# A change to a kernel

A Trainium2 kernel in Tile. Each change is traced through the code before it is run; then its result is given, and at the end why.

## The inputs

From the reference program:

~~~python
kernel_name = 'mk_gnn_preln_d1_gnn_r16_673c24'
~~~

The reference program's inputs, by name, type and shape:

~~~text
x: float32 [1024, 512]
src: int32 [16384]
dst: int32 [16384]
L0_gnn_cond: float32 [16, 256, 512]
L0_gnn_bn_w: float32 [512]
L0_gnn_bn_b: float32 [512]
L0_gnn_gcn_in_w: float32 [512, 512]
L0_gnn_gcn_in_b: float32 [512]
L0_gnn_gcn_out_w: float32 [512, 512]
L0_gnn_gcn_out_b: float32 [512]
L0_gnn_Wq: float32 [4, 512, 512]
L0_gnn_Wk: float32 [4, 512, 512]
L0_gnn_Wv: float32 [4, 512, 512]
L0_gnn_Wo: float32 [4, 512, 512]
L0_gnn_ln2_w: float32 [4, 512]
L0_gnn_ln2_b: float32 [4, 512]
L0_gnn_ln3_w: float32 [4, 512]
L0_gnn_ln3_b: float32 [4, 512]
L0_gnn_geglu_w: float32 [4, 512, 4096]
L0_gnn_geglu_b: float32 [4, 4096]
L0_gnn_ffo_w: float32 [4, 2048, 512]
L0_gnn_ffo_b: float32 [4, 512]
~~~

## The kernel

This version passes the check below. Parts that the changes do not touch are left out, as marked.

~~~python
from contextlib import ExitStack
import concourse.bass as bass
import concourse.tile as tile
from concourse import mybir
from concourse.masks import make_identity
from concourse._compat import with_exitstack
F32 = mybir.dt.float32
F16 = mybir.dt.float16
BF16 = mybir.dt.bfloat16
I32 = mybir.dt.int32
AF = mybir.ActivationFunctionType
OP = mybir.AluOpType
AX = mybir.AxisListType
P = 128
EPS = 1e-5
RSQRT_SEED = float(0x5F3759DF)
@with_exitstack
def gnn_kernel(
    ctx: ExitStack,
    tc: tile.TileContext,
    x: bass.AP,
    src: bass.AP,
# ... lines 23 to 43 left out
):
    nc = tc.nc
    N, D = x.shape
    E = src.shape[0]
    BS, M, DC = cond.shape
    L = Wq.shape[0]
    DFF = ffo_w.shape[1]
    H = 8
    DH = D // H
    NB = N // P
    KC = D // P
    HP = H // 2
    ET = E // P
    NPG = N // BS
    NG = NB
    R = DFF // D
    MB = M // P
    assert (D, DC, DH, NPG) == (512, 512, 64, 64) and M == 256
    const = ctx.enter_context(tc.tile_pool(name="const", bufs=1))
    slots = ctx.enter_context(tc.tile_pool(name="slots", bufs=36))
    work = ctx.enter_context(tc.tile_pool(name="work", bufs=10))
    hpool = ctx.enter_context(tc.tile_pool(name="hpool", bufs=1))
    rows = ctx.enter_context(tc.tile_pool(name="rows", bufs=2))
    small = ctx.enter_context(tc.tile_pool(name="small", bufs=4))
    dram = ctx.enter_context(tc.tile_pool(name="dram", bufs=1, space=bass.MemoryType.DRAM))
    psum = ctx.enter_context(tc.tile_pool(name="psum", bufs=8, space=bass.MemoryType.PSUM))
    def bank(name):
        return psum.tile([P, 512], F32, tag="bank", name=name)
    def t512(name, dtype=F32):
        return work.tile([P, 512], dtype, tag="t512", name=name)
    def slot(name):
        return slots.tile([P, 2, 512], F32, tag="slot", name=name)
    def slots_of(n, name):
        return [slot(f"{name}_{i}") for i in range(n)]
    def load_w(w2d, name):
        w = slots_of(2, name)
        for i in range(2):
            nc.sync.dma_start(
                w[i], w2d[2 * i * P:2 * (i + 1) * P, :].rearrange("(k p) f -> p k f", p=P)
            )
        return w
    def load_row(vec, offset, name):
        t = rows.tile([P, D], F32, tag="row", name=name)
        nc.sync.dma_start(
            t, bass.AP(tensor=vec.tensor, offset=vec.offset + offset, ap=[[0, P], [1, D]])
        )
        return t
    def four(t):
        return t.rearrange("p (a b) -> p a b", a=4)
    def rsqrt(var, name, eps=0.0):
        k = var.shape[1]
        def t(n, dtype=F32):
            return small.tile([P, k], dtype, tag=f"rs_{n}{k}", name=f"{n}_{name}",
                              bufs=4 if k == 1 else 2)
        v = t("v")
        nc.vector.tensor_scalar(v, var, float(eps), None, OP.add)
        half = t("half", I32)
        nc.vector.tensor_scalar(half, v.bitcast(I32), 1, None, OP.logical_shift_right)
        y = t("y")
        nc.vector.tensor_scalar(y.bitcast(I32), half, -1.0, RSQRT_SEED, OP.mult, OP.add)
        for i in range(3):
            a = t("a")
            nc.vector.scalar_tensor_tensor(a, y, -0.5, v, OP.mult, OP.mult)
            b = t("b")
            nc.vector.tensor_tensor(b, a, y, OP.mult)
            y2 = t("y")
            nc.vector.scalar_tensor_tensor(y2, b, 1.5, y, OP.add, OP.mult)
            y = y2
        return y
    def moments(xts, name):
        n = len(xts)
        mv = small.tile([P, 2 * n], F32, tag=f"mv{n}", name=f"mv_{name}", bufs=2)
        for i, xt in enumerate(xts):
            st = small.tile([P, 6], F32, tag="st", name=f"st_{name}_{i}")
            nc.vector.bn_stats(st, xt)
            nc.vector.bn_aggr(mv[:, 2 * i:2 * i + 2], st)
        return mv, rsqrt(mv.rearrange("p (n c) -> p n c", c=2)[:, :, 1], name, EPS)
    def scaled(xts, mv, rstd, name):
        xns = []
        for i, xt in enumerate(xts):
            xn = t512(f"xn_{name}_{i}")
            nc.vector.tensor_scalar(xn, xt, mv[:, 2 * i:2 * i + 1], rstd[:, i:i + 1],
                                    OP.subtract, OP.mult)
            xns.append(xn)
        return xns
    def normalised(xts, name):
        return scaled(xts, *moments(xts, name), name)
    def transposed(t, name):
        pt = bank(f"tr_{name}")
        for k in range(4):
            nc.tensor.transpose(pt[:, k * P:(k + 1) * P], t[:, k * P:(k + 1) * P], ident)
        return pt
    ident = const.tile([P, P], F32, name="ident")
    make_identity(nc, ident)
    ones = const.tile([P, 1], F32, name="ones")
    nc.vector.memset(ones, 1.0)
    cols = const.tile([P, 4 * L * KC + 2 * KC], F32, name="cols")
    gcols = const.tile([P, L * 2 * DFF // P], F32, name="gcols")
    dinv = const.tile([P, NB], F32, name="dinv")
    c_dram = dram.tile([NB, P, N], F32, name="c_dram")
    LN2W, LN2B, LN3W, LN3B = (i * L * KC for i in range(4))
    BNW = 4 * L * KC
    BNB = BNW + KC
    hall = hpool.tile([P, NB, D], F32, name="hall")
    h = [hall[:, nb, :] for nb in range(NB)]
    cond_dram = dram.tile([NG, P, 7 * 512], F32, name="cond_dram")
    def sums_of_b(t, b11, b12, b21, b22, t1, t2, t4, t_last=None):
        t.tensor_tensor(t1, b12, b11, OP.subtract)
        t.tensor_tensor(b12, b22, b12, OP.subtract)
        t.tensor_tensor(t2, b22, t1, OP.subtract)
        (t_last or t).tensor_tensor(t4, b21, t2, OP.subtract)
    def sums_of_a(t, a11, a12, a21, a22, s1, s2, s4):
        t.tensor_tensor(s1, a21, a22, OP.add)
        t.tensor_tensor(a21, a11, a21, OP.subtract)
        t.tensor_tensor(s2, s1, a11, OP.subtract)
        t.tensor_tensor(s4, a12, s2, OP.subtract)
    def halves_of(t):
        return t.rearrange("p (a b) -> p a b", a=2)
    def cond_blocks(t):
        b = [halves_of(t[i][:, j, :]) for i in range(4) for j in range(2)]
        return [b[0], b[1], b[3], b[6], b[4], b[5], b[2]]
    def prepare_cond(g):
        t = slots_of(4, f"ct_0_{g}")
        tiles = raw_conds.pop(g)
        for i, ctile in enumerate(tiles):
            pt = transposed(ctile, f"cond_{g}_{i}")
            r0 = (i % MB) * P
            to = t[i // MB].rearrange("p a (b c) -> p a b c", b=2)[:, :, :, r0:r0 + P]
            of = pt.rearrange("p (a b c) -> p a b c", a=2, b=2)
            if i % 2:
                nc.vector.tensor_copy(to, of)
            else:
                nc.scalar.copy(to, of)
        b = [t[i][:, j, :] for i in range(4) for j in range(2)]
        sums_of_b(nc.gpsimd, b[0], b[2], b[1], b[3], b[4], b[5], b[6])
        unsaved.append((g, t))
        return cond_blocks(t)
    unsaved, raw_conds = [], {}
    def fetch_cond(g):
        if g < NG:
            raw_conds[g] = [t512(f"cond_{g}_{i}") for i in range(2 * MB)]
            for i, ctile in enumerate(raw_conds[g]):
                nc.sync.dma_start(
                    ctile, cond[2 * g + i // MB, (i % MB) * P:(i % MB + 1) * P, :]
                )
    def save_conds():
        while unsaved:
            g, t = unsaved.pop()
            for i in range(4):
                to = cond_dram[g][:, 1024 * i:min(1024 * (i + 1), 3584)]
                nc.sync.dma_start(to, t[i].rearrange("p a b -> p (a b)")[:, :to.shape[1]])
    def load_cond(l, g):
        t = slots_of(4, f"ct_{l}_{g}")
        for i in range(4):
            of = cond_dram[g][:, 1024 * i:min(1024 * (i + 1), 3584)]
            nc.sync.dma_start(t[i].rearrange("p a b -> p (a b)")[:, :of.shape[1]], of)
        return cond_blocks(t)
    def next_cond(l, g):
        if g < NG:
            conds[l, g] = load_cond(l, g) if l else prepare_cond(g)
    conds = {}
    graph = ExitStack()
    gp = graph.enter_context(tc.tile_pool(name="graph", bufs=1))
    edges_i = gp.tile([ET, 2, P], I32, name="edges_i")
    nc.sync.dma_start(edges_i[:, 0, :], src.rearrange("(t p) -> t p", p=P))
    nc.scalar.dma_start(edges_i[:, 1, :], dst.rearrange("(t p) -> t p", p=P))
    xs = slots_of(NB // 2, "x")
    xb = [xs[nb // 2][:, nb % 2, :] for nb in range(NB)]
    for nb in range(NB):
        (nc.scalar if nb % 2 else nc.sync).dma_start(xb[nb], x[nb * P:(nb + 1) * P, :])
    w_in = load_w(gcn_in_w, "w_in")
    ids_f = slot("ids_f").rearrange("p a b -> p (a b)")
    nc.gpsimd.iota(ids_f, pattern=[[1, N]], base=0, channel_multiplier=0,
                   allow_small_or_imprecise_dtypes=True)
    ids = gp.tile([P, N], F16, name="ids")
    tid = gp.tile([P, 1], I32, name="tid")
    nc.gpsimd.iota(tid, pattern=[[0, 1]], base=0, channel_multiplier=1)
    n_cols = cols.shape[1]
    prow = gp.tile([n_cols, P], F32, name="prow")
    at = 0
# ... lines 224 to 229 left out
    grow = gp.tile([P, P], F32, name="grow")
    nc.gpsimd.dma_start(grow, geglu_b.rearrange("l (c p) -> (l c) p", p=P))
    WIN = 48
    AHEAD = (WIN - N // ET) // 2
    first_of = [min(max(t * (N // ET) - AHEAD, 0), N - WIN) for t in range(ET)]
    edges_f = gp.tile([ET, 3, P], F32, name="edges_f")
    nc.vector.tensor_copy(edges_f[:, 2, :], edges_i[:, 1, :])
    first = gp.tile([P, 2], F32, name="first")
# ... lines 238 to 240 left out
    part_i = gp.tile([ET, 2, P], I32, name="part_i")
    nc.vector.tensor_scalar(part_i[:, 0, :], edges_i[:, 0, :], P - 1, None, OP.bitwise_and)
    nc.vector.tensor_scalar(part_i[:, 1, :], edges_i[:, 0, :], 7, None, OP.logical_shift_right)
    high = gp.tile([ET, P], F32, name="high")
# ... lines 245 to 249 left out
    ends = gp.tile([P, 2], F32, name="ends")
    nc.vector.tensor_reduce(ends[:, 0:1], edges_f[:, 2, :], AX.X, OP.min)
    nc.vector.tensor_reduce(ends[:, 1:2], edges_f[:, 2, :], AX.X, OP.max)
    outside = gp.tile([P, 2], F32, name="outside")
    nc.vector.tensor_tensor(outside[:, 0:1], ends[:, 0:1], first[:, 0:1], OP.is_lt)
    nc.vector.tensor_tensor(outside[:, 1:2], ends[:, 1:2], first[:, 1:2], OP.is_ge)
    pe = bank("edges")
    for i in range(2):
        nc.tensor.transpose(pe[:, i * P:(i + 1) * P], edges_f[:, i, :], ident)
    pout = bank("outside")
    nc.tensor.matmul(pout[:1, :2], ones, outside, start=True, stop=True)
    pc = bank("pc")
    nc.tensor.transpose(pc[:, :n_cols], prow, ident[:n_cols, :n_cols])
    pg = bank("pg")
    nc.tensor.transpose(pg[:, :P], grow, ident)
    edges_t = gp.tile([P, 2, ET], F32, name="edges_t")
    nc.scalar.copy(edges_t, pe[:, :2 * P].rearrange("p (a b) -> p a b", a=2))
    low_t, key_t = edges_t[:, 0, :], edges_t[:, 1, :]
    n_out = gp.tile([1, 2], F32, name="n_out")
    nc.vector.tensor_copy(n_out, pout[:1, :2])
    total_out = gp.tile([1, 1], I32, name="total_out")
    nc.vector.tensor_tensor(total_out, n_out[:, 0:1], n_out[:, 1:2], OP.add)
    nc.scalar.copy(cols, pc[:, :n_cols])
    nc.scalar.copy(gcols, pg[:, :P])
    nc.scalar.copy(ids, ids_f)
    unsorted = nc.values_load(total_out, min_val=0, max_val=2 * P)
    h0T = [slots_of(2, f"h0T{i}") for i in range(2)]
    for i in range(2):
        blocks = range(4 * i, 4 * i + 4)
        for nb, xn in zip(blocks, normalised([xb[nb] for nb in blocks], f"x{i}")):
            pt = transposed(xn, f"x{nb}")
            c0 = (nb % 4) * P
            for k in range(2):
                nc.scalar.activation(h0T[i][k][:, :, c0:c0 + P], four(pt)[:, 2 * k:2 * k + 2, :],
                                     AF.Relu)
    bmv = small.tile([P, KC, 2], F32, tag="bmv", name="bmv", bufs=1)
    bst = small.tile([P, KC, 2, 6], F32, tag="bst", name="bst", bufs=1)
# ... lines 287 to 291 left out
    bvar = small.tile([P, KC], F32, tag="bvar", name="bvar", bufs=1)
    nc.vector.tensor_copy(bvar, bmv[:, :, 1])
    brs = rsqrt(bvar, "bn", EPS)
    bscale, bmean, bshift = (small.tile([P, KC], F32, tag=f"{n}", name=f"{n}", bufs=1)
                             for n in ("bscale", "bmean", "bshift"))
    nc.vector.tensor_tensor(bscale, brs, cols[:, BNW:BNW + KC], OP.mult)
    nc.vector.tensor_tensor(bmean, bmv[:, :, 0], bscale, OP.mult)
    nc.vector.tensor_tensor(bshift, cols[:, BNB:BNB + KC], bmean, OP.subtract)
    for i in range(2):
        for k in range(KC):
            hk = h0T[i][k // 2][:, k % 2, :]
            if k % 2:
                nc.vector.tensor_scalar(hk, hk, bscale[:, k:k + 1], bshift[:, k:k + 1],
                                        OP.mult, OP.add)
            else:
                nc.scalar.activation(hk, hk, AF.Identity, bias=bshift[:, k:k + 1],
                                     scale=bscale[:, k:k + 1])
    def project_block(nb, hT, w, name, hs, scale=None):
        ph = bank(f"hw_{name}_{nb}")
        c0 = (nb % 4) * P
        for k in range(KC):
            nc.tensor.matmul(ph, hT[nb // 4][k // 2][:, k % 2, c0:c0 + P],
                             w[k // 2][:, k % 2, :], start=(k == 0), stop=(k == KC - 1))
        if scale is None:
            nc.scalar.copy(hs[nb], ph)
        else:
            nc.vector.tensor_scalar(hs[nb], ph, scale[:, nb:nb + 1], None, OP.mult)
    def rows_of(name):
        pairs = slots_of(NB // 2, name)
        return [pairs[nb // 2][:, nb % 2, :] for nb in range(NB)]
    C = slots_of(NB, "c")
    by_source = [c.rearrange("p a (s n) -> p (a s) n", n=P) for c in C]
    sums_t = slot("sums_t").rearrange("p a b -> p (a b)")
    def sum_sources(d):
        nc.vector.tensor_reduce(sums_t[:, d * P:(d + 1) * P],
                                by_source[d].rearrange("p s n -> p n s"), AX.X, OP.add)
    def low_hot(t, name):
        hot = gp.tile([P, P], BF16, tag="low", name=name, bufs=6)
        nc.vector.tensor_scalar(hot, ids[:, :P], low_t[:, t:t + 1], None, OP.is_equal)
        return hot
    def touched(t):
        f = first_of[t]
        return range(f // P, (f + WIN - 1) // P + 1)
    acc = {}
    def count(t):
        low = low_hot(t, f"lo_{t}")
        hot = gp.tile([P, NB, WIN], BF16, tag="hot", name=f"hot_{t}", bufs=6)
        nc.vector.tensor_scalar(hot.rearrange("p s n -> p (s n)"), ids[:, :NB * WIN],
                                key_t[:, t:t + 1], None, OP.is_equal)
        for d in touched(t):
            begun = d in acc
            if not begun:
                acc[d] = [bank(f"cs_{d}_{i}") for i in range(2)]
            done = t + 1 == ET or d not in touched(t + 1)
            n0, n1 = max(first_of[t], d * P), min(first_of[t] + WIN, (d + 1) * P)
            for i in range(2):
                nc.tensor.matmul(
                    acc[d][i].rearrange("p (s n) -> p s n", n=P)[:, :, n0 - d * P:n1 - d * P],
                    low, hot[:, 4 * i:4 * i + 4, n0 - first_of[t]:n1 - first_of[t]],
                    start=not begun, stop=done, skip_group_check=True)
                if done:
                    nc.scalar.copy(C[d][:, i, :], acc[d][i])
            if done:
                sum_sources(d)
    def count_any():
        pe = bank("edges_any")
        for i, of in enumerate((edges_f[:, 2, :], high)):
            nc.tensor.transpose(pe[:, i * P:(i + 1) * P], of, ident)
        both = slot("both")[:, :, :ET]
        nc.vector.tensor_copy(both, pe[:, :2 * P].rearrange("p (a b) -> p a b", a=2))
        masks = slot("masks").rearrange("p a (s t) -> p (a s) t", t=ET)
        for s in range(NB):
            nc.vector.tensor_scalar(masks[:, s, :], both[:, 1, :], float(s), None, OP.is_equal)
        for half in range(2):
            of = [bank(f"ca_{half}_{s}") for s in range(NB)]
            for t in range(ET):
                low = low_hot(t, f"la_{half}_{t}")
                for s in range(NB):
                    hot = gp.tile([P, 512], BF16, tag="hot", name=f"ha_{half}_{t}_{s}", bufs=6)
                    nc.vector.tensor_scalar(hot, ids[:, half * 512:(half + 1) * 512],
                                            both[:, 0, t:t + 1], masks[:, s, t:t + 1],
                                            OP.is_equal, OP.mult)
                    nc.tensor.matmul(of[s], low, hot, start=(t == 0), stop=(t == ET - 1))
            for s in range(NB):
                for q in range(4):
                    nc.scalar.copy(by_source[half * 4 + q][:, s, :], of[s][:, q * P:(q + 1) * P])
        for d in range(NB):
            sum_sources(d)
    raw_wk, raw_wv = load_w(Wk[0], "wk_0"), load_w(Wv[0], "wv_0")
    fetch_cond(0)
    fetch_cond(1)
    hs_in = rows_of("hs_in")
    for nb in range(NB):
        project_block(nb, h0T, w_in, "in", hs_in)
        for t in range(nb * ET // NB, (nb + 1) * ET // NB):
            count(t)
        if nb == NB // 2:
            next_cond(0, 0)
    with tc.If(unsorted > 0):
        count_any()
    pdeg = bank("deg")
    for d in range(NB):
        nc.tensor.matmul(pdeg[:, d:d + 1], sums_t[:, d * P:(d + 1) * P], ones,
                         start=True, stop=True, skip_group_check=True)
    deg = small.tile([P, NB], F32, tag="deg", name="deg", bufs=1)
    nc.vector.tensor_scalar(deg, pdeg[:, :NB], 1.0, None, OP.add)
    nc.vector.tensor_copy(dinv, rsqrt(deg, "deg"))
    for d in range(NB):
        nc.sync.dma_start(c_dram[d], C[d].rearrange("p a b -> p (a b)"))
    def aggregate(hs, name, emit):
        for d in range(NB):
            pa = bank(f"agg_{name}_{d}")
            for s in range(NB):
                nc.tensor.matmul(pa, by_source[d][:, s, :], hs[s],
                                 start=(s == 0), stop=(s == NB - 1))
            emit(d, pa, hs[d])
    bias_in = load_row(gcn_in_b, 0, "bias_in")
    def into_h(d, pa, own):
        nc.vector.tensor_tensor(h[d], pa, own, OP.add)
        nc.vector.scalar_tensor_tensor(h[d], h[d], dinv[:, d:d + 1], bias_in, OP.mult, OP.add)
    for nb in range(NB):
        own = hs_in[nb]
        if nb % 2:
            nc.vector.tensor_scalar(own, own, dinv[:, nb:nb + 1], None, OP.mult)
        else:
            nc.scalar.mul(own, own, dinv[:, nb:nb + 1])
    def acc_tile(name):
        return accs.tile([P, 512], F32, tag="acc", name=name)
    def norm(blocks, name):
        return dict(zip(blocks, normalised([h[nb] for nb in blocks], name)))
    def turn(xn, to_halves, c0, wcol, bcol, name, by=(0, 1)):
        pt = transposed(xn, name)
        for k in range(KC):
            to = to_halves[k // 2][:, k % 2, c0:c0 + P]
            of = pt[:, k * P:(k + 1) * P]
            w, b = cols[:, wcol + k:wcol + k + 1], cols[:, bcol + k:bcol + k + 1]
            if by[k % 2]:
                nc.vector.tensor_scalar(to, of, w, b, OP.mult, OP.add)
            else:
                nc.scalar.activation(to, of, AF.Identity, bias=b, scale=w)
    def blocks_of_w(w):
        return [w[k][:, :, d * M:(d + 1) * M] for d in range(2) for k in range(2)]
    def weight_sums(w, name):
        s = slots_of(2, name)
        blk = blocks_of_w(w)
        s1, s2, s4 = (halves_of(s[i // 2][:, i % 2, :]) for i in range(3))
        sums_of_a(nc.gpsimd, *blk, s1, s2, s4)
        return [blk[0], blk[1], s4, blk[3], s1, s2, blk[2]]
    def multiply(to, left, right, cols_of, start):
        for n, (l0, l1, r0, r1) in enumerate(cols_of):
            at = to if len(cols_of) == 1 else to[:, n * (r1 - r0):(n + 1) * (r1 - r0)]
            for k in range(2):
                nc.tensor.matmul(at, left[:, k, l0:l1], right[:, k, r0:r1],
                                 start=start and n == 0 and k == 0,
                                 stop=n == len(cols_of) - 1 and k == 1, skip_group_check=True)
    def seven(name, product, c11, c12, c21, c22, s1=None):
        b, c, d = (bank(f"{n}_{name}") for n in ("pb", "pc", "pd"))
        begun = s1 is not None
        if not begun:
            a = bank(f"pa_{name}")
            product(0, a, True)
            s1 = acc_tile(f"s1_{name}")
            nc.scalar.copy(s1, a)
        product(5, b, True)
        u2 = acc_tile(f"u2_{name}")
        nc.vector.tensor_tensor(u2, b, s1, OP.add)
        product(6, c, True)
        u3 = acc_tile(f"u3_{name}")
        nc.vector.tensor_tensor(u3, c, u2, OP.add)
        product(4, d, True)
        nc.vector.tensor_tensor(c22, halves_of(d), halves_of(u3), OP.add)
        if not begun:
            product(1, a, False)
            nc.scalar.copy(c11, halves_of(a))
        product(3, c, False)
        nc.vector.tensor_tensor(c21, halves_of(c), halves_of(u2), OP.add)
        product(2, d, False)
        nc.vector.tensor_tensor(c12, halves_of(d), halves_of(u2), OP.add)
    def blocks_out(t):
        return [t[d][:, :, b * M:(b + 1) * M] for d in range(2) for b in range(2)]
    def of_k(w, right):
        return lambda i, to, start: multiply(
            to, w[i], right[i], [(c * P, (c + 1) * P, 0, M) for c in range(2)], start)
    def of_v(w, right):
        return lambda i, to, start: multiply(
            to, right[i], w[i], [(c * P, (c + 1) * P, 0, M) for c in range(2)], start)
    def kv(l, g, wk, wv, between=lambda: None, begun=None):
        right = conds.pop((l, g))
        if begun is None:
            kT, v, s1 = slots_of(2, f"kT_{l}_{g}"), slots_of(2, f"v_{l}_{g}"), (None, None)
        else:
            kT, v, s1 = begun
        k11, k12, k21, k22 = blocks_out(kT)
        v11, v21, v12, v22 = blocks_out(v)
        seven(f"k_{l}_{g}", of_k(wk, right), k11, k12, k21, k22, s1[0])
        between()
        seven(f"v_{l}_{g}", of_v(wv, right), v11, v12, v21, v22, s1[1])
        return kT, v
    def begin_kv(l, g, wk, wv):
        right = conds[l, g]
        kT, v = slots_of(2, f"kT_{l}_{g}"), slots_of(2, f"v_{l}_{g}")
        firsts = slot(f"s1_{l}_{g}")
        s1 = [firsts[:, i, :] for i in range(2)]
        a = [bank(f"pa_{x}_{l}_{g}") for x in "kv"]
        of = [of_k(blocks_of_w(wk), right), of_v(blocks_of_w(wv), right)]
        for i in range(2):
            of[i](0, a[i], True)
            nc.scalar.copy(s1[i], a[i])
        for i in range(2):
            of[i](1, a[i], False)
            nc.scalar.copy(blocks_out((kT, v)[i])[0], halves_of(a[i]))
        return kT, v, s1
    def scores(l, g, qT, kT):
        c0 = (g % 4) * P
        probs = []
        banks = [bank(f"sc_{l}_{g}_{u}") for u in range(4)]
        for c2 in range(2):
            for a in range(2):
                for j in range(2):
                    pj = slice(j * DH, (j + 1) * DH)
                    for b in range(2):
                        nc.tensor.matmul(
                            banks[2 * c2 + j][b * NPG:(b + 1) * NPG, a * M:(a + 1) * M],
                            qT[g // 4][c2][pj, a, c0 + b * NPG:c0 + (b + 1) * NPG],
                            kT[c2][pj, a, b * M:(b + 1) * M], start=True, stop=True)
        for u in range(4):
            ps3 = banks[u].rearrange("p (a m) -> p a m", a=2)
            nmax = small.tile([P, 2], F32, tag="nmax", name=f"nmax_{l}_{g}_{u}")
            nc.vector.tensor_reduce(nmax, ps3, AX.X, OP.max, negate=True)
            pr = t512(f"pr_{l}_{g}_{u}")
            pr3 = pr.rearrange("p (a m) -> p a m", a=2)
            tot = small.tile([P, 2], F32, tag="tot", name=f"tot_{l}_{g}_{u}")
            for a in range(2):
                nc.scalar.activation(pr3[:, a, :], ps3[:, a, :], AF.Exp,
                                     bias=nmax[:, a:a + 1], accum_out=tot[:, a:a + 1])
            inv = small.tile([P, 2], F32, tag="inv", name=f"inv_{l}_{g}_{u}")
            nc.vector.reciprocal(inv, tot)
            for a in range(2):
                nc.vector.tensor_scalar(pr3[:, a, :], pr3[:, a, :], inv[:, a:a + 1], None, OP.mult)
            probs.append(pr)
        return probs
    def mix(l, g, probs, v, between=lambda: None):
        oT = t512(f"oT_{l}_{g}")
        po = bank(f"po_{l}_{g}")
# ... lines 536 to 548 left out
        last = None
# ... lines 550 to 567 left out
    def attn_out(l, g, oT, wo):
        pw = bank(f"pw_{l}_{g}")
        for c in range(HP):
            nc.tensor.matmul(pw, oT[:, c * P:(c + 1) * P], wo[c // 2][:, c % 2, :],
                             start=(c == 0), stop=(c == HP - 1))
        nc.vector.tensor_tensor(h[g], pw, h[g], OP.add)
    def order7(blk, s1, s2, s4):
        return [blk[0], blk[1], s4, blk[3], s1, s2, blk[2]]
    def load_geglu(l, r):
        return [load_w(geglu_w[l][:, r * D:(r + 1) * D], f"wval_{l}_{r}"),
                load_w(geglu_w[l][:, DFF + r * D:DFF + (r + 1) * D], f"wgate_{l}_{r}")]
    def load_out(l, r):
        return load_w(ffo_w[l][r * D:(r + 1) * D, :], f"wff_{l}_{r}")
    def geglu_weights(l, r, wval, wgate):
        s = slots_of(3, f"ges_{l}_{r}")
        sums_of_a(nc.gpsimd, *wval, *wgate, *s)
        return order7([*wval, *wgate], *s)
    def out_weights(t, l, r, wff):
        s = slots_of(2, f"wffs_{l}_{r}")
        b11, b12, b21, b22 = (wff[k][:, :, d * M:(d + 1) * M] for k in range(2) for d in range(2))
        t1, t2, t4 = (halves_of(s[i // 2][:, i % 2, :]) for i in range(3))
        sums_of_b(t, b11, b12, b21, b22, t1, t2, t4)
        return [b11, b21, b22, t4, t1, t2, b12]
    class Quad:
        def __init__(self, l, r, c, left, right, fT):
            self.n, self.c, self.fT = f"{l}_{r}_{c}", c, fT
            self.cv = l * 2 * DFF // P + r * KC + c
            self.left, self.right = left, right
        def product(self, i, to, start):
            multiply(to, self.left[i], self.right[i],
                     [(self.c * P, (self.c + 1) * P, 0, 512)], start)
        def first(self):
            self.a = bank(f"ga_{self.n}")
            self.product(0, self.a, True)
            self.s1 = acc_tile(f"gs1_{self.n}")
            nc.scalar.copy(self.s1, self.a)
        def second(self):
            self.product(1, self.a, False)
        def gate(self, pre, name):
            cg = self.cv + DFF // P
            nc.scalar.activation(pre, pre, AF.Gelu, bias=gcols[:, cg:cg + 1])
        def rest(self):
# ... lines 610 to 630 left out
            return lambda: nc.vector.scalar_tensor_tensor(f0, self.a, bias, g0, OP.add, OP.mult)
    def quads_of(l, r, left, right):
        fT = [slots_of(2, f"fT_{l}_{r}_{i}") for i in range(2)]
        return fT, slots_of(3, f"fs_{l}_{r}"), [Quad(l, r, c, left, right, fT) for c in range(KC)]
    def geglu(quads, fT, s, begun, beside=lambda c: None):
        for c, q in enumerate(quads):
            if not begun:
# ... lines 638 to 652 left out
        return order7([*fT[0], *fT[1]], *s)
    def ffn_out(l, r, s, left, right, last):
        n = f"{l}_{r}_{s}"
        t = nc.vector if last else nc.gpsimd
        a, b, c, d = (bank(f"{x}_{n}") for x in ("fa", "fb", "fc", "fd"))
        h11, h12, h21, h22 = (hall[:, 4 * i + 2 * s:4 * i + 2 * s + 2, j * M:(j + 1) * M]
                              for i in range(2) for j in range(2))
        def product(i, to, start):
            multiply(to, left[i], right[i],
                     [((2 * s + q) * P, (2 * s + q + 1) * P, 0, M) for q in range(2)], start)
        product(0, a, True)
        s1 = acc_tile(f"fs1_{n}")
        nc.scalar.copy(s1, a)
        product(6, c, True)
        s7 = acc_tile(f"fs7_{n}")
        nc.scalar.copy(s7, c)
        product(4, d, True)
        nc.vector.tensor_tensor(h22, halves_of(d), h22, OP.add)
        product(5, b, True)
        u2 = acc_tile(f"fu2_{n}")
        nc.vector.tensor_tensor(u2, b, s1, OP.add)
        t.tensor_tensor(h21, halves_of(u2), h21, OP.add)
        t.tensor_tensor(h12, halves_of(u2), h12, OP.add)
        t.tensor_tensor(s7, s7, u2, OP.add)
        t.tensor_tensor(h22, halves_of(s7), h22, OP.add)
        product(1, a, False)
        nc.vector.tensor_tensor(h11, halves_of(a), h11, OP.add)
        product(3, c, False)
        nc.vector.tensor_tensor(h21, halves_of(c), h21, OP.add)
        product(2, d, False)
        nc.vector.tensor_tensor(h12, halves_of(d), h12, OP.add)
    xns = {}
    def into_h_and_norm(d, pa, own):
        into_h(d, pa, own)
        xns.update(norm([d], f"ln2_0_{d}"))
        if d == 1:
            next_cond(0, 1)
        if d >= 2:
            turn_first(0, [d - 2])
    def turn_first(l, blocks):
        for nb in blocks:
            xn, c0 = xns.pop(nb), nb % 4 * P
            if l < L:
                turn(xn, lnT[nb // 4], c0, LN2W + l * KC, LN2B + l * KC, f"ln2_{l}_{nb}")
            else:
                pt = transposed(xn, f"hT_{nb}")
                for k in range(2):
                    nc.scalar.copy(lnT[nb // 4][k][:, :, c0:c0 + P],
                                   four(pt)[:, 2 * k:2 * k + 2, :])
    lnT = [slots_of(2, f"ln2T_0_{i}") for i in range(2)]
    begun = begin_kv(0, 0, raw_wk, raw_wv)
    aggregate(hs_in, "in", into_h_and_norm)
    graph.close()
    accs = ctx.enter_context(tc.tile_pool(name="accs", bufs=6))
    def load_rest(l):
        return (load_w(Wq[l], f"wq_{l}"), load_w(Wo[l], f"wo_{l}"),
                load_row(ffo_b, l * D, f"ffb_{l}"))
    def load_projections(l):
        wk, wv = load_w(Wk[l], f"wk_{l}"), load_w(Wv[l], f"wv_{l}")
        wk, wv = weight_sums(wk, f"wks_{l}"), weight_sums(wv, f"wvs_{l}")
        next_cond(l, 0)
        return (wk, wv, *load_rest(l))
    def load_last():
        w = load_w(gcn_out_w, "w_out")
        bias = load_row(gcn_out_b, 0, "bias_out")
        again = slots_of(NB, "ce")
        for d in range(NB):
            by_source[d] = again[d].rearrange("p a (s n) -> p (a s) n", n=P)
            nc.sync.dma_start(again[d].rearrange("p a b -> p (a b)"), c_dram[d])
        return w, bias
    projections = (weight_sums(raw_wk, "wks_0"), weight_sums(raw_wv, "wvs_0"), *load_rest(0))
    left_to_turn = [NB - 2, NB - 1]
    for l in range(L):
        wk, wv, wq, wo, ffb = projections
        kv_next = kv(l, 0, wk, wv, begun=begun)
        begun = None
        turn_first(l, left_to_turn)
        if l:
            next_cond(l, 1)
        qT = []
        for i in range(2):
            qt = slots_of(2, f"qT_{l}_{i}")
            for c in range(HP):
                pq = bank(f"pq_{l}_{i}_{c}")
                for k in range(KC):
                    nc.tensor.matmul(pq, wq[k // 2][:, k % 2, c * P:(c + 1) * P],
                                     lnT[i][k // 2][:, k % 2, :],
                                     start=(k == 0), stop=(k == KC - 1))
                nc.scalar.mul(qt[c // 2][:, c % 2, :], pq, DH ** -0.5)
            qT.append(qt)
        ln3T = [slots_of(2, f"ln3T_{l}_{i}") for i in range(2)]
        ln3S = slots_of(3, f"ln3S_{l}")
        right = [ln3T[0][0], ln3T[0][1], ln3T[1][1], ln3S[2], ln3S[0], ln3S[1], ln3T[1][0]]
        def ln3_norm(nb):
            ln3_scale(nb, moments([h[nb]], f"ln3_{l}_{nb}"))
        def ln3_scale(nb, of):
            xns[nb], = scaled([h[nb]], *of, f"ln3_{l}_{nb}")
            nc.gpsimd.tensor_tensor(h[nb], h[nb], ffb, OP.add)
        def ln3_turn(nb, by=(0, 1)):
            turn(xns.pop(nb), ln3T[nb // 4], nb % 4 * P, LN3W + l * KC, LN3B + l * KC,
                 f"ln3_{l}_{nb}", by)
        def ln3_sums(t, nb):
            c0 = nb % 4 * P
            of = [ln3T[i][k][:, :, c0:c0 + P] for k in range(2) for i in range(2)]
            sums_of_b(t, *of, *(x[:, :, c0:c0 + P] for x in ln3S), nc.gpsimd)
# ... lines 758 to 781 left out
        kT, v = kv_next
# ... lines 783 to 798 left out
        ln3_sums(nc.vector, g)
        last = l == L - 1
        lnT = None
        base, fetched = [], {}
        def fetch_x(nb):
            fetched[nb] = t512(f"x_again_{nb}")
            nc.sync.dma_start(fetched[nb], x[nb * P:(nb + 1) * P, :])
        def base_of(nb):
            if not base:
                base.extend(rows_of("base"))
                fetch_x(0)
            if nb + 1 < NB:
                fetch_x(nb + 1)
            xt = fetched.pop(nb)
            xn, = normalised([xt], f"again_{nb}")
            nc.vector.scalar_tensor_tensor(base[nb], xn, 0.0, xt, OP.max, OP.add)
        def after_set(which):
            if last:
                xns.update({nb: h[nb] for nb in which})
            else:
                for i in range(0, len(which), 2):
                    xns.update(norm(which[i:i + 2], f"ln2_{l + 1}_{which[i]}"))
        for r in range(R):
            if r:
                wff = out_weights(nc.gpsimd, l, r, raw_out)
            else:
                raw_out = load_out(l, 0)
            if r + 1 < R:
                raw = load_geglu(l, r + 1)
            if r:
                fT, fS, quads = quads_of(l, r, left, right)
                beside = lambda c: None
                if last and r >= R - 2:
                    beside = lambda c: base_of(4 * (r - R + 2) + c)
            else:
                wff = []
                beside = lambda c: wff.extend(
                    out_weights(nc.vector, l, 0, raw_out) if c == 2 else [])
            fT = geglu(quads, fT, fS, not r, beside)
            if r + 1 < R:
                raw_out = load_out(l, r + 1)
                left = geglu_weights(l, r + 1, *raw)
                for s in range(2):
                    ffn_out(l, r, s, fT, wff, False)
            else:
                lnT = [slots_of(2, f"ln2T_{l + 1}_{i}") for i in range(2)]
                if last:
                    w_out, bias_out = load_last()
                else:
                    projections = load_projections(l + 1)
                ffn_out(l, r, 0, fT, wff, True)
                after_set([0, 1, 4, 5])
                ffn_out(l, r, 1, fT, wff, True)
                turn_first(l + 1, [0, 1, 4, 5])
                left_to_turn = [2, 3, 6, 7]
                after_set(left_to_turn)
    turn_first(L, left_to_turn)
    def into_out(d, pa, own):
        nc.gpsimd.tensor_tensor(base[d], base[d], bias_out, OP.add)
        ot = t512(f"ot_{d}")
        nc.vector.tensor_tensor(ot, pa, own, OP.add)
        nc.vector.scalar_tensor_tensor(ot, ot, dinv[:, d:d + 1], base[d], OP.mult, OP.add)
        nc.sync.dma_start(out[d * P:(d + 1) * P, :], ot)
    hs_out = rows_of("hs_out")
    for nb in range(NB):
        project_block(nb, lnT, w_out, "out", hs_out, dinv)
    aggregate(hs_out, "out", into_out)
_INS = [
# ... lines 867 to 872 left out
def kernel(**inputs):
# ... lines 874 to 879 left out
    arrays, args = {}, []
    for name in _INS:
        a = _np.ascontiguousarray(inputs[name])
        arrays[f"in_{name}_dram"] = a
        args.append(
            nc.dram_tensor(
# ... lines 886 to 889 left out
    args.append(
        nc.dram_tensor("out_0_dram", shape, _mybir.dt.float32, kind="ExternalOutput").ap()
# ... lines 892 to 897 left out
~~~

## The check

Each version is built for the chip and then run in the instruction-level simulator with its race detector on. The run must end, and the outputs must be finite and agree with the reference within bounds. A version can fail by a data race, a semaphore race, a deadlock, NaN or inf, wrong values, a read of memory that it has not written, or a refusal by the build. The simulator fills memory that was never written with NaN and refuses most reads of bytes that still belong to an earlier tile. Tile gives a tile its slot at its first write; tiles of one tag take their slots in the order in which the code first writes them, while other ready work may be reordered; a deadlock over slots is found when the kernel is built. The race detector takes semaphore waits and drains, with what follows from them, as order. Queue order serves between TensorE's matmuls and transposes, except in the row-tile case below; on another engine it does not order a compute instruction's write after an earlier compute instruction's read, whatever the distance. It also counts as data races, when nothing orders them, two engines on one PSUM bank and 32-partition quadrant, reads included; two matmuls from different row tiles of one tiling mode into one bank and quadrant; and two Pool instructions in which different Q7 cores both read or both write the same 16 partitions, the cores being counted from each operand's start partition. A wait on an engine's compute instruction covers its earlier compute instructions. Most reads of SBUF or PSUM bytes last written under another tensor's name are refused, padding included.

## Change 1, to the kernel above

~~~diff
--- before.py
+++ after.py
@@ -202,6 +202,37 @@
         if g < NG:
             conds[l, g] = load_cond(l, g) if l else prepare_cond(g)
     conds = {}
+    def blocks_of_w(w):
+        return [w[k][:, :, d * M:(d + 1) * M] for d in range(2) for k in range(2)]
+    def multiply(to, left, right, cols_of, start):
+        for n, (l0, l1, r0, r1) in enumerate(cols_of):
+            at = to if len(cols_of) == 1 else to[:, n * (r1 - r0):(n + 1) * (r1 - r0)]
+            for k in range(2):
+                nc.tensor.matmul(at, left[:, k, l0:l1], right[:, k, r0:r1],
+                                 start=start and n == 0 and k == 0,
+                                 stop=n == len(cols_of) - 1 and k == 1, skip_group_check=True)
+    def blocks_out(t):
+        return [t[d][:, :, b * M:(b + 1) * M] for d in range(2) for b in range(2)]
+    def of_k(w, right):
+        return lambda i, to, start: multiply(
+            to, w[i], right[i], [(c * P, (c + 1) * P, 0, M) for c in range(2)], start)
+    def of_v(w, right):
+        return lambda i, to, start: multiply(
+            to, right[i], w[i], [(c * P, (c + 1) * P, 0, M) for c in range(2)], start)
+    def begin_kv(l, g, wk, wv):
+        right = conds[l, g]
+        kT, v = slots_of(2, f"kT_{l}_{g}"), slots_of(2, f"v_{l}_{g}")
+        firsts = slot(f"s1_{l}_{g}")
+        s1 = [firsts[:, i, :] for i in range(2)]
+        a = [bank(f"pa_{x}_{l}_{g}") for x in "kv"]
+        of = [of_k(blocks_of_w(wk), right), of_v(blocks_of_w(wv), right)]
+        for i in range(2):
+            of[i](0, a[i], True)
+            nc.scalar.copy(s1[i], a[i])
+        for i in range(2):
+            of[i](1, a[i], False)
+            nc.scalar.copy(blocks_out((kT, v)[i])[0], halves_of(a[i]))
+        return kT, v, s1
     graph = ExitStack()
     gp = graph.enter_context(tc.tile_pool(name="graph", bufs=1))
     edges_i = gp.tile([ET, 2, P], I32, name="edges_i")
@@ -265,6 +296,8 @@
     edges_t = gp.tile([P, 2, ET], F32, name="edges_t")
     nc.scalar.copy(edges_t, pe[:, :2 * P].rearrange("p (a b) -> p a b", a=2))
     low_t, key_t = edges_t[:, 0, :], edges_t[:, 1, :]
+    minus_low = gp.tile([P, ET], F32, name="minus_low")
+    nc.scalar.mul(minus_low, pe[:, :P], -1.0)
     n_out = gp.tile([1, 2], F32, name="n_out")
     nc.vector.tensor_copy(n_out, pout[:1, :2])
     total_out = gp.tile([1, 1], I32, name="total_out")
@@ -306,53 +339,70 @@
             else:
                 nc.scalar.activation(hk, hk, AF.Identity, bias=bshift[:, k:k + 1],
                                      scale=bscale[:, k:k + 1])
-    def project_block(nb, hT, w, name, hs, scale=None):
+    def project_steps(nb, hT, w, name, hs, scale=None):
         ph = bank(f"hw_{name}_{nb}")
         c0 = (nb % 4) * P
         for k in range(KC):
             nc.tensor.matmul(ph, hT[nb // 4][k // 2][:, k % 2, c0:c0 + P],
-                             w[k // 2][:, k % 2, :], start=(k == 0), stop=(k == KC - 1))
+                             w[k // 2][:, k % 2, :], start=(k == 0), stop=(k == KC - 1),
+                             skip_group_check=True)
+            yield
         if scale is None:
             nc.scalar.copy(hs[nb], ph)
         else:
             nc.vector.tensor_scalar(hs[nb], ph, scale[:, nb:nb + 1], None, OP.mult)
+    def project_block(*args):
+        for _ in project_steps(*args):
+            pass
     def rows_of(name):
         pairs = slots_of(NB // 2, name)
         return [pairs[nb // 2][:, nb % 2, :] for nb in range(NB)]
     C = slots_of(NB, "c")
     by_source = [c.rearrange("p a (s n) -> p (a s) n", n=P) for c in C]
     sums_t = slot("sums_t").rearrange("p a b -> p (a b)")
-    def sum_sources(d):
+    def degrees(d):
         nc.vector.tensor_reduce(sums_t[:, d * P:(d + 1) * P],
                                 by_source[d].rearrange("p s n -> p n s"), AX.X, OP.add)
     def low_hot(t, name):
         hot = gp.tile([P, P], BF16, tag="low", name=name, bufs=6)
         nc.vector.tensor_scalar(hot, ids[:, :P], low_t[:, t:t + 1], None, OP.is_equal)
         return hot
+    def low_hots(t, n):
+        off = gp.tile([P, n, P], BF16, tag="off", name=f"off_{t}", bufs=2)
+        for i in range(n):
+            nc.scalar.activation(off[:, i, :], ids[:, :P], AF.Abs, bias=minus_low[:, t + i:t + i + 1])
+        nc.scalar.activation(off, off, AF.Relu, bias=1.0, scale=-1.0)
+        return [off[:, i, :] for i in range(n)]
+    HALF = P // 2
+    acc, counted, lows = {}, {}, {}
     def touched(t):
         f = first_of[t]
-        return range(f // P, (f + WIN - 1) // P + 1)
-    acc = {}
+        return range(f // HALF, (f + WIN - 1) // HALF + 1)
     def count(t):
-        low = low_hot(t, f"lo_{t}")
-        hot = gp.tile([P, NB, WIN], BF16, tag="hot", name=f"hot_{t}", bufs=6)
+        if t % 8 == 0:
+            lows.update(zip(range(t + 4, t + 8), low_hots(t + 4, 4)))
+        low = lows.pop(t) if t in lows else low_hot(t, f"lo_{t}")
+        hot = gp.tile([P, NB, WIN], BF16, tag="hot", name=f"hot_{t}", bufs=10)
         nc.vector.tensor_scalar(hot.rearrange("p s n -> p (s n)"), ids[:, :NB * WIN],
                                 key_t[:, t:t + 1], None, OP.is_equal)
-        for d in touched(t):
-            begun = d in acc
+        for j in touched(t):
+            begun = j in acc
             if not begun:
-                acc[d] = [bank(f"cs_{d}_{i}") for i in range(2)]
-            done = t + 1 == ET or d not in touched(t + 1)
-            n0, n1 = max(first_of[t], d * P), min(first_of[t] + WIN, (d + 1) * P)
-            for i in range(2):
-                nc.tensor.matmul(
-                    acc[d][i].rearrange("p (s n) -> p s n", n=P)[:, :, n0 - d * P:n1 - d * P],
-                    low, hot[:, 4 * i:4 * i + 4, n0 - first_of[t]:n1 - first_of[t]],
-                    start=not begun, stop=done, skip_group_check=True)
-                if done:
-                    nc.scalar.copy(C[d][:, i, :], acc[d][i])
+                acc[j] = bank(f"cs_{j}")
+            done = t + 1 == ET or j not in touched(t + 1)
+            n0, n1 = max(first_of[t], j * HALF), min(first_of[t] + WIN, (j + 1) * HALF)
+            to = acc[j].rearrange("p (s n) -> p s n", n=HALF)
+            nc.tensor.matmul(to[:, :, n0 - j * HALF:n1 - j * HALF],
+                             low, hot[:, :, n0 - first_of[t]:n1 - first_of[t]],
+                             start=not begun, stop=done, skip_group_check=True)
             if done:
-                sum_sources(d)
+                nc.scalar.copy(by_source[j // 2][:, :, j % 2 * HALF:(j % 2 + 1) * HALF], to)
+                if j % 2:
+                    counted[j // 2] = t
+        for d, when in list(counted.items()):
+            if t - when >= 8:
+                degrees(d)
+                del counted[d]
     def count_any():
         pe = bank("edges_any")
         for i, of in enumerate((edges_f[:, 2, :], high)):
@@ -362,31 +412,43 @@
         masks = slot("masks").rearrange("p a (s t) -> p (a s) t", t=ET)
         for s in range(NB):
             nc.vector.tensor_scalar(masks[:, s, :], both[:, 1, :], float(s), None, OP.is_equal)
-        for half in range(2):
-            of = [bank(f"ca_{half}_{s}") for s in range(NB)]
+        for quarter in range(4):
+            of = [bank(f"ca_{quarter}_{s}") for s in range(4)]
+            n0 = quarter * 2 * P
             for t in range(ET):
-                low = low_hot(t, f"la_{half}_{t}")
-                for s in range(NB):
-                    hot = gp.tile([P, 512], BF16, tag="hot", name=f"ha_{half}_{t}_{s}", bufs=6)
-                    nc.vector.tensor_scalar(hot, ids[:, half * 512:(half + 1) * 512],
-                                            both[:, 0, t:t + 1], masks[:, s, t:t + 1],
-                                            OP.is_equal, OP.mult)
-                    nc.tensor.matmul(of[s], low, hot, start=(t == 0), stop=(t == ET - 1))
-            for s in range(NB):
-                for q in range(4):
-                    nc.scalar.copy(by_source[half * 4 + q][:, s, :], of[s][:, q * P:(q + 1) * P])
+                low = low_hot(t, f"la_{quarter}_{t}")
+                for s in range(4):
+                    hot = t512(f"ha_{quarter}_{t}_{s}", BF16).rearrange("p (a n) -> p a n", a=2)
+                    for i in range(2):
+                        nc.vector.tensor_scalar(hot[:, i, :], ids[:, n0:n0 + 2 * P],
+                                                both[:, 0, t:t + 1],
+                                                masks[:, 2 * s + i, t:t + 1],
+                                                OP.is_equal, OP.mult)
+                    nc.tensor.matmul(of[s], low, hot.rearrange("p a n -> p (a n)"),
+                                     start=(t == 0), stop=(t == ET - 1))
+            for s in range(4):
+                for i in range(2):
+                    for q in range(2):
+                        nc.scalar.copy(by_source[2 * quarter + q][:, 2 * s + i, :],
+                                       of[s][:, (2 * i + q) * P:(2 * i + q + 1) * P])
         for d in range(NB):
-            sum_sources(d)
+            degrees(d)
     raw_wk, raw_wv = load_w(Wk[0], "wk_0"), load_w(Wv[0], "wv_0")
     fetch_cond(0)
     fetch_cond(1)
     hs_in = rows_of("hs_in")
-    for nb in range(NB):
-        project_block(nb, h0T, w_in, "in", hs_in)
-        for t in range(nb * ET // NB, (nb + 1) * ET // NB):
-            count(t)
-        if nb == NB // 2:
+    steps = (step for nb in range(NB) for step in project_steps(nb, h0T, w_in, "in", hs_in))
+    for t in range(ET):
+        if t % (ET // (NB * KC)) == 0:
+            next(steps)
+        count(t)
+        if t == ET // 2:
             next_cond(0, 0)
+    for _ in steps:
+        pass
+    begun = begin_kv(0, 0, raw_wk, raw_wv)
+    for d in counted:
+        degrees(d)
     with tc.If(unsorted > 0):
         count_any()
     pdeg = bank("deg")
@@ -398,6 +460,7 @@
     nc.vector.tensor_copy(dinv, rsqrt(deg, "deg"))
     for d in range(NB):
         nc.sync.dma_start(c_dram[d], C[d].rearrange("p a b -> p (a b)"))
+    next_cond(0, 1)
     def aggregate(hs, name, emit):
         for d in range(NB):
             pa = bank(f"agg_{name}_{d}")
@@ -429,21 +492,12 @@
                 nc.vector.tensor_scalar(to, of, w, b, OP.mult, OP.add)
             else:
                 nc.scalar.activation(to, of, AF.Identity, bias=b, scale=w)
-    def blocks_of_w(w):
-        return [w[k][:, :, d * M:(d + 1) * M] for d in range(2) for k in range(2)]
     def weight_sums(w, name):
         s = slots_of(2, name)
         blk = blocks_of_w(w)
         s1, s2, s4 = (halves_of(s[i // 2][:, i % 2, :]) for i in range(3))
         sums_of_a(nc.gpsimd, *blk, s1, s2, s4)
         return [blk[0], blk[1], s4, blk[3], s1, s2, blk[2]]
-    def multiply(to, left, right, cols_of, start):
-        for n, (l0, l1, r0, r1) in enumerate(cols_of):
-            at = to if len(cols_of) == 1 else to[:, n * (r1 - r0):(n + 1) * (r1 - r0)]
-            for k in range(2):
-                nc.tensor.matmul(at, left[:, k, l0:l1], right[:, k, r0:r1],
-                                 start=start and n == 0 and k == 0,
-                                 stop=n == len(cols_of) - 1 and k == 1, skip_group_check=True)
     def seven(name, product, c11, c12, c21, c22, s1=None):
         b, c, d = (bank(f"{n}_{name}") for n in ("pb", "pc", "pd"))
         begun = s1 is not None
@@ -467,14 +521,6 @@
         nc.vector.tensor_tensor(c21, halves_of(c), halves_of(u2), OP.add)
         product(2, d, False)
         nc.vector.tensor_tensor(c12, halves_of(d), halves_of(u2), OP.add)
-    def blocks_out(t):
-        return [t[d][:, :, b * M:(b + 1) * M] for d in range(2) for b in range(2)]
-    def of_k(w, right):
-        return lambda i, to, start: multiply(
-            to, w[i], right[i], [(c * P, (c + 1) * P, 0, M) for c in range(2)], start)
-    def of_v(w, right):
-        return lambda i, to, start: multiply(
-            to, right[i], w[i], [(c * P, (c + 1) * P, 0, M) for c in range(2)], start)
     def kv(l, g, wk, wv, between=lambda: None, begun=None):
         right = conds.pop((l, g))
         if begun is None:
@@ -487,20 +533,6 @@
         between()
         seven(f"v_{l}_{g}", of_v(wv, right), v11, v12, v21, v22, s1[1])
         return kT, v
-    def begin_kv(l, g, wk, wv):
-        right = conds[l, g]
-        kT, v = slots_of(2, f"kT_{l}_{g}"), slots_of(2, f"v_{l}_{g}")
-        firsts = slot(f"s1_{l}_{g}")
-        s1 = [firsts[:, i, :] for i in range(2)]
-        a = [bank(f"pa_{x}_{l}_{g}") for x in "kv"]
-        of = [of_k(blocks_of_w(wk), right), of_v(blocks_of_w(wv), right)]
-        for i in range(2):
-            of[i](0, a[i], True)
-            nc.scalar.copy(s1[i], a[i])
-        for i in range(2):
-            of[i](1, a[i], False)
-            nc.scalar.copy(blocks_out((kT, v)[i])[0], halves_of(a[i]))
-        return kT, v, s1
     def scores(l, g, qT, kT):
         c0 = (g % 4) * P
         probs = []
@@ -685,10 +717,12 @@
     def into_h_and_norm(d, pa, own):
         into_h(d, pa, own)
         xns.update(norm([d], f"ln2_0_{d}"))
-        if d == 1:
-            next_cond(0, 1)
         if d >= 2:
             turn_first(0, [d - 2])
+    def ready_first(l, blocks):
+        for i in range(0, len(blocks), 2):
+            pair = blocks[i:i + 2]
+            xns.update({nb: h[nb] for nb in pair} if l == L else norm(pair, f"ln2_{l}_{pair[0]}"))
     def turn_first(l, blocks):
         for nb in blocks:
             xn, c0 = xns.pop(nb), nb % 4 * P
@@ -700,7 +734,6 @@
                     nc.scalar.copy(lnT[nb // 4][k][:, :, c0:c0 + P],
                                    four(pt)[:, 2 * k:2 * k + 2, :])
     lnT = [slots_of(2, f"ln2T_0_{i}") for i in range(2)]
-    begun = begin_kv(0, 0, raw_wk, raw_wv)
     aggregate(hs_in, "in", into_h_and_norm)
     graph.close()
     accs = ctx.enter_context(tc.tile_pool(name="accs", bufs=6))
@@ -724,7 +757,7 @@
     left_to_turn = [NB - 2, NB - 1]
     for l in range(L):
         wk, wv, wq, wo, ffb = projections
-        kv_next = kv(l, 0, wk, wv, begun=begun)
+        kv_next = kv(l, 0, wk, wv, lambda: ready_first(l, left_to_turn[2:]) if l else None, begun)
         begun = None
         turn_first(l, left_to_turn)
         if l:
@@ -804,20 +837,11 @@
             fetched[nb] = t512(f"x_again_{nb}")
             nc.sync.dma_start(fetched[nb], x[nb * P:(nb + 1) * P, :])
         def base_of(nb):
-            if not base:
-                base.extend(rows_of("base"))
-                fetch_x(0)
             if nb + 1 < NB:
                 fetch_x(nb + 1)
             xt = fetched.pop(nb)
             xn, = normalised([xt], f"again_{nb}")
             nc.vector.scalar_tensor_tensor(base[nb], xn, 0.0, xt, OP.max, OP.add)
-        def after_set(which):
-            if last:
-                xns.update({nb: h[nb] for nb in which})
-            else:
-                for i in range(0, len(which), 2):
-                    xns.update(norm(which[i:i + 2], f"ln2_{l + 1}_{which[i]}"))
         for r in range(R):
             if r:
                 wff = out_weights(nc.gpsimd, l, r, raw_out)
@@ -831,6 +855,9 @@
                 if last and r >= R - 2:
                     beside = lambda c: base_of(4 * (r - R + 2) + c)
             else:
+                if last:
+                    base.extend(rows_of("base"))
+                    fetch_x(0)
                 wff = []
                 beside = lambda c: wff.extend(
                     out_weights(nc.vector, l, 0, raw_out) if c == 2 else [])
@@ -847,11 +874,12 @@
                 else:
                     projections = load_projections(l + 1)
                 ffn_out(l, r, 0, fT, wff, True)
-                after_set([0, 1, 4, 5])
+                ready_first(l + 1, [0, 1, 4, 5])
                 ffn_out(l, r, 1, fT, wff, True)
                 turn_first(l + 1, [0, 1, 4, 5])
                 left_to_turn = [2, 3, 6, 7]
-                after_set(left_to_turn)
+                ready_first(l + 1, left_to_turn[:2])
+    ready_first(L, left_to_turn[2:])
     turn_first(L, left_to_turn)
     def into_out(d, pa, own):
         nc.gpsimd.tensor_tensor(base[d], base[d], bias_out, OP.add)
~~~

### Trace

1. Hunks in order.
   - `blocks_of_w`, `multiply`, `blocks_out`, `of_k`, `of_v` and `begin_kv` move above the graph section, with their bodies unchanged.
   - `minus_low` is new: [P, ET] in `gp`, written from bank `pe`.
   - `project_block` becomes a generator, `project_steps`, plus a wrapper; `sum_sources` is renamed `degrees`.
   - `low_hots` adds tag `off` (2 buffers); `hot` goes from 6 to 10 buffers; `count` uses one bank per 64 destinations.
   - `count_any` goes from two halves over 8 banks to four quarters over 4, with its `hot` tiles in tag `t512`.
   - The main loop interleaves projection with counting; `begin_kv` moves before the `If`; `next_cond(0, 1)` moves before `aggregate`.
   - `after_set` becomes `ready_first`, with the last pair deferred; `base` and `fetch_x(0)` move to r = 0 of the last layer.

2. Sizes. `edges_t` is [P, 2, ET] and is copied from 2·P columns, so ET = 128. N = 1024, so N // ET = 8, AHEAD = 20 and `first_of[t]` = clamp(8t−20, 0, 976). `gcols` takes `pg[:, :P]`, so L·2·DFF/P = 128. NB = 8 and KC = 4.

3. Does the generator finish? `t % (128 // 32) == 0` holds at t = 0, 4, ..., 124, which is 32 calls for 32 yields. The fifth call resumes block 0, issues its `nc.scalar.copy(hs[nb], ph)`, then opens block 1. After the 32nd call, block 7's copy is pending, and `for _ in steps: pass` runs it. All of `hs_in` is written before `nc.scalar.mul(own, own, ...)`.

4. Does each one-hot exist for its t? At t = 0, `low_hots(4, 4)` fills keys 4..7 and t = 0..3 use `low_hot`. At t = 120 the keys are 124..127, and the last bias column is 127, inside `minus_low`. The values are Relu(1−|id−low|), 1 at equality and 0 elsewhere. Differences up to 127 are exact in BF16. `minus_low` comes from `pe[:, :P]`, the same columns as `low_t`. The in-place Relu reads what the four Abs wrote, a dependency that Tile tracks. The Trainium skill lists abs and relu as fillers in every activation table set, and takes bias as an immediate or pointer.

5. Does any count column stay unwritten, or get cleared? `acc[j]` is 8·64 fp32 = 2048 B, one whole bank.
   - t = 0: f = 0, j = 0, columns 0..47 with start. t = 3: f = 4, columns 4..51.
   - t = 6: f = 28 touches j = 0 (28..63) and j = 1 (64..75). Bank j = 1 gets its own start.
   - t = 64: f = 492 touches j = 7 (492..511) and j = 8 (512..539).
   - t = 127: f = 976, j = 15, columns 976..1023.

   The Trainium skill's rule is that a matmul without the first flag overwrites where the bit is clear and adds where it is set. One start per bank, with every later matmul of that bank in the same group, keeps this exact. All 64 columns are reached. The projection group open at the same time sits in another bank.

6. Are copies and degrees complete? j = 14 is last touched at t = 122 (f = 956); t = 123 has f = 964, so `done` fires and only then does `nc.scalar.copy` read. j = 15 finishes at t = 127. `degrees(d)` waits 8 trips after the odd half: j = 13 ends at t = 114 and is summed at 122. Only d = 7 remains, taken by `for d in counted`. Every `sums_t` column is written before `pdeg`.

7. Can banks run out? Counting holds at most two `acc` banks and one `hw`. `prepare_cond` at t = 64 adds transposes, each released by its copy; `begin_kv` adds two. `count_any` holds 4. All releases come from copies written earlier in the code than the wait needing them, so no cycle forms out of 8.

8. Can `count_any` starve in `t512`? `cond_1_*` hold 4 of 10 until `next_cond(0, 1)`, which now follows the `If`. Six are left, and each `ha_` tile is released by its one matmul. Its indices: `of[s]` columns are i·256 + q·128, matching `(2 * i + q) * P`, source 2s+i and destination block 2·quarter+q. All 64 blocks are covered.

9. Slots, of 36. Around the `If`, the live tiles are `C` 8, `sums_t` 1, raw weights 4, `hs_in` 4, `ct_0_0` 4 and `begin_kv` 3, making 24. `both` and `masks` give 26, while `w_in` and `h0T` have had their last readers. Later `ct_0_1` adds 4 and `lnT` adds 4, with `both`, `masks` and `sums_t` gone: 31. The old order wrote `ct_0_1` at d == 1, before `lnT` at d >= 2, so the sequence of first writes there is unchanged.

10. Space, in bytes with 32-byte rounding.
    - slots 147456, work 20480, hpool 16384, rows 4096, const 1376: 189792.
    - graph: `edges_i` 1024, `ids` 2048, `prow` and `grow` 1024, `edges_f` 1536, `part_i` 1024, `high` 512, `edges_t` 1024, `minus_low` 512, `low` 1536, `hot` 10·768 = 7680, `off` 2·1024 = 2048, six tiny tiles 192: 20160.
    - small, from printed tags: about 2688.

    The total is about 212640, against 208 KiB = 212992. It fits by a few hundred bytes. Tiles in the omitted setup lines could erode this, so the margin is not fully decidable. `accs` (12288) replaces the graph pool later and fits in its space.

11. Is `xns` filled before `turn_first`? At the end of layer l, blocks 0, 1, 4, 5, then 2 and 3, are normalised. Blocks 6 and 7 come from the `between` lambda inside `kv`, run before `turn_first(l, left_to_turn)`. At l = 0 the lambda returns None, and `aggregate` has already set 6 and 7. After the loop, `ready_first(L, left_to_turn[2:])` supplies h[6] and h[7]. `h` is final after the second `ffn_out`, and `kv` does not write it. The last `kv` parameter, `begun`, is in its right position.

12. `base` is extended at r = 0 of the last layer, before `base_of` at r >= R−2. `x_again_0` is held longer, one of ten `t512`; its consumer `base_of(0)` fetches block 1 and then reads block 0. Parts of `geglu` and `rest` are left out, but one longer-held slot blocks nothing printed. `rows_of` assigns no slot until the first write.

13. `begin_kv` before the `If` reads `conds[0, 0]`, set at t = 64, and the loaded raw weights. The in-place `weight_sums` come later and are ordered by Tile after those reads.

14. Weighing: no certain fault appears. The riskiest access is the strided accumulation into the shared 64-column banks, closed by `start=not begun` on a bank owned by one j. The leftover risk is a build refusal over the thin SBUF margin. The forecast is a pass.

Verdict before the run: it passes the check (chance of passing: 77 in 100).

### Result

The version deadlocked.

~~~text
DeadlockException: Deadlock detected!
Tile ffb_1_14497 (needed by I-14498, InstDMACopy from kernel.py::87) is waiting for a slot of tag 'row' of pool 'rows' (bufs=2); all of that tag's slots are held by bias_in_10662, ffb_0_11082.
Tile ha_0_0_0_1288 (needed by I-1267, BassTileConditionalBlock from kernel.py::452) is waiting for a slot of tag 't512' of pool 'work' (bufs=10); only 4 of that tag's slots are held (by cond_1_0_410, cond_1_1_411, cond_1_2_412, cond_1_3_413), but this control-flow block can't start until as many are free as its body uses.
If the tiles on a line above must be live at the same time, raise bufs= for their tag or give some of them another tag.
  line 921, in kernel: with _tile.TileContext(nc) as tc:
~~~

## Trying a fix

The second line names the block of `with tc.If(unsorted > 0):`. It cannot start until as many `t512` slots are free as its body uses. Change 1 made `hot = t512(...)` in `count_any`, 4·128·4 = 2048 tiles over 10 slots, so the body likely claims all 10. `fetch_cond(1)` wrote `cond_1_0` to `cond_1_3` earlier, and only `next_cond(0, 1)`, after the block, reads them: 6 are free, and the block waits forever. The `row` line follows: `bias_in` and `ffb_0` have their readers behind the block. A repair can take the body out of `t512`. Tag `hot` serves: its 10 slots are freed by the counting matmuls before the block. Its 768 bytes hold 256 BF16 columns, so each half gets its own tile, and neither the prefetch nor the space changes.

~~~diff
--- before.py
+++ after.py
@@ -419,12 +419,15 @@
                 low = low_hot(t, f"la_{quarter}_{t}")
                 for s in range(4):
-                    hot = t512(f"ha_{quarter}_{t}_{s}", BF16).rearrange("p (a n) -> p a n", a=2)
                     for i in range(2):
-                        nc.vector.tensor_scalar(hot[:, i, :], ids[:, n0:n0 + 2 * P],
+                        hot = gp.tile([P, 2 * P], BF16, tag="hot",
+                                      name=f"ha_{quarter}_{t}_{s}_{i}", bufs=10)
+                        nc.vector.tensor_scalar(hot, ids[:, n0:n0 + 2 * P],
                                                 both[:, 0, t:t + 1],
                                                 masks[:, 2 * s + i, t:t + 1],
                                                 OP.is_equal, OP.mult)
-                    nc.tensor.matmul(of[s], low, hot.rearrange("p a n -> p (a n)"),
-                                     start=(t == 0), stop=(t == ET - 1))
+                        nc.tensor.matmul(of[s][:, 2 * i * P:2 * (i + 1) * P], low, hot,
+                                         start=(t == 0 and i == 0),
+                                         stop=(t == ET - 1 and i == 1),
+                                         skip_group_check=True)
             for s in range(4):
                 for i in range(2):
~~~

The new tiles in the body are then only `low`, `hot`, two `slot` tiles and PSUM banks, all free once counting and `begin_kv` end, so `cond_1_*` may stay. The two halves share a bank: one start clears it and the second half overwrites on clear bits, as in `multiply`. No tag grows. What remains is the thin SBUF margin of step 10 and a fault hidden in the later slot order; a pass is more likely than not. Chance of passing: 84 in 100.

The patched version passed the check.

The run confirms that taking the body out of `t512` ends the deadlock and that the build accepts the unchanged pool sizes; the patched version was not run on a chip. The patch cures the fault for the check. It gives up the 512-column matmul of `count_any`: 4096 of 256 columns replace 2048. Writing `next_cond(0, 1)` before the `If` is another place to mend, untested.

## Why change 1 failed

The rule comes from the message: for a tag whose tiles in the body are all first written there, a control-flow block starts only when as many slots are free as its body uses, up to `bufs`, so slots that recycle inside the body do not lower its demand.

The kernel before the change also kept the second group's raw tiles live across the `If`, since `next_cond(0, 1)` ran at `d == 1` inside `aggregate`. Its body took `hot` from pool `gp`, a tag with no tile needed past the block.

On a chip. The build stops while the instructions are being ordered, so no program exists and nothing reaches a chip.

The trace in hindsight. Step 8 went wrong. It asked the right question and counted the slots held and left correctly, then closed with "each `ha_` tile is released by its one matmul". That assumed that slots can recycle inside an `If` before it starts. Tile schedules an `If` as one discrete unit, so the body's demand has to be met at its start.

Step 7 used the same recycling reasoning for banks ("All releases come from copies written earlier"). Its result stands, but not for that reason: the body puts 17 tiles (`edges_any` and sixteen `ca_`) through tag `bank`, so by the same rule it asks for all 8 banks, not the 4 that the step names, and the printed bank tiles written before the block also have their last readers before it.

Step 10's sum recounts to 212640, but its `const` 1376 silently takes L = 4. The patched version built with the same pool sizes. Step 14's "no certain fault appears" falls with step 8.

To carry over. For each tag whose tiles in a Tile `If` body are all first written there, count the tiles of that tag still live across the block whose last reader is written after it; the body's full demand, up to `bufs`, must be free before the block starts.
